# A change to a kernel

A Trainium2 kernel in raw Bass for eight cores. Each change is traced through the code before it is run; then its result is given, and at the end why.

## The inputs

From the reference program:

~~~python
kernel_name = 'mk_vit_tower_d4_tok_img256_r4_0267ca'
~~~

The reference program's inputs, by name, type and shape, before any split over the cores:

~~~text
x: float32 [2, 64, 128, 64]
L0_tok_W: float32 [64, 1152]
L0_attn_W: float32 [64, 64]
L0_ffn_gate_w: float32 [64, 16]
L0_ffn_gate_b: float32 [16]
L0_ffn_w1: float32 [16, 64, 128]
L0_ffn_w2: float32 [16, 64, 128]
L0_ffn_w3: float32 [16, 128, 64]
L1_attn_ln1_g: float32 [64]
L1_attn_ln1_b: float32 [64]
L1_attn_qkv_w: float32 [64, 192]
L1_attn_qkv_b: float32 [192]
L1_attn_bias_table: float32 [1023]
L1_attn_scale: float32 []
L1_attn_proj_w: float32 [64, 64]
L1_attn_proj_b: float32 [64]
L1_attn_ln2_g: float32 [64]
L1_attn_ln2_b: float32 [64]
L1_ffn_router_w: float32 [8, 64]
L1_ffn_w1: float32 [8, 64, 64]
L1_ffn_b1: float32 [8, 64]
L1_ffn_w2: float32 [8, 64, 64]
L1_ffn_b2: float32 [8, 64]
L2_attn_Wq: float32 [4, 64, 64]
L2_attn_Wk: float32 [4, 64, 64]
L2_attn_Wv: float32 [4, 64, 64]
L2_attn_Wo: float32 [4, 64, 64]
L2_attn_bo: float32 [4, 64]
L2_attn_ln1_g: float32 [4, 64]
L2_attn_ln1_b: float32 [4, 64]
L2_attn_W1: float32 [4, 64, 256]
L2_attn_b1: float32 [4, 256]
L2_attn_W2: float32 [4, 256, 64]
L2_attn_b2: float32 [4, 64]
L2_attn_ln2_g: float32 [4, 64]
L2_attn_ln2_b: float32 [4, 64]
L2_ffn_router_w1: float32 [64, 32]
L2_ffn_router_b1: float32 [32]
L2_ffn_router_w2: float32 [32, 6]
L2_ffn_router_b2: float32 [6]
L2_ffn_expert_w1: float32 [6, 64, 64]
L2_ffn_expert_b1: float32 [6, 64]
L2_ffn_expert_w2: float32 [6, 64, 64]
L2_ffn_expert_b2: float32 [6, 64]
L2_ffn_expert_w3: float32 [6, 64, 64]
L2_ffn_expert_b3: float32 [6, 64]
L3_attn_WQ: float32 [64, 512]
L3_attn_WK: float32 [64, 512]
L3_attn_WV: float32 [64, 512]
L3_attn_Wout: float32 [512, 64]
L3_attn_bout: float32 [64]
L3_ffn_sW1: float32 [64, 64]
L3_ffn_sb1: float32 [64]
L3_ffn_sW2: float32 [64, 128]
L3_ffn_sb2: float32 [128]
L3_ffn_sW3: float32 [128, 64]
L3_ffn_sb3: float32 [64]
L3_ffn_eW1: float32 [4, 64, 128]
L3_ffn_eb1: float32 [4, 128]
L3_ffn_eW2: float32 [4, 128, 64]
L3_ffn_eb2: float32 [4, 64]
L3_ffn_eW3: float32 [4, 64, 64]
L3_ffn_eb3: float32 [4, 64]
L3_ffn_gW: float32 [64, 4]
L3_ffn_gb: float32 [4]
~~~

## The kernel

This version passes the check below. Parts that the changes do not touch are left out, as marked.

~~~python
from contextlib import ExitStack
import numpy as np
import concourse.bass as bass
from concourse import mybir
F32 = mybir.dt.float32
F32R = mybir.dt.float32r
U32 = mybir.dt.uint32
ACT = mybir.ActivationFunctionType
ALU = mybir.AluOpType
AX = mybir.AxisListType
P = 128
CORES, BATCHES = 8, 2
SHARES = CORES // BATCHES
C, TIME, V = 64, 128, 64
D = 64
# ... lines 16 to 18 left out
NT = N // P
BANK = 512
G = N // BANK
TPG = BANK // P
OWN = N // SHARES
NTO = OWN // P
# ... lines 25 to 31 left out
LAYERS, FF, HEADS2 = 4, 256, 8
# ... lines 33 to 36 left out
HALF = TPG // 2 * P
# ... lines 38 to 128 left out
        self.sem, self.base = nc.alloc_semaphore(name), 0
# ... lines 130 to 133 left out
def wide(ap, n):
    return ap.unsqueeze(2).to_broadcast([ap.shape[0], ap.shape[1], n])
def rows_over(ap, n):
    return ap.unsqueeze(1).to_broadcast([ap.shape[0], n, ap.shape[1]])
class Tower:
# ... lines 139 to 142 left out
    def sb(self, name, shape, dt=F32, ctx=None):
        self.named[name] = self.named.get(name, 0) + 1
        if self.named[name] > 1:
            name = f"{name}_{self.named[name]}"
        return (ctx or self.ctx).enter_context(self.nc.sbuf_tensor(name, shape, dt))
    def counter(self, name):
        if name not in self.counters:
            self.counters[name] = Signal(self.nc, name)
        return self.counters[name]
    def w(self, name):
        return self.w_full[:, self.full[name]]
    def r(self, name):
        return self.w_row[:, self.row[name]]
    def keep_warm(self, bank, products):
        for _ in range(products):
            self.nc.tensor.matmul(self.ps[:, bank, :], self.idle[:, 0:P], self.idle[:, :], start=True, stop=True)
def embed_stage(tw, x, wk, early, full, row):
    nc, h, ps = tw.nc, tw.h, tw.ps
    NB = NPATCH + 1
    PARTS = 2
    NI = NPATCH // 2 // PARTS
    wk_landed, ident_landed, attn_landed = (nc.alloc_semaphore(n) for n in ("wk_landed", "ident_landed", "attn_landed"))
    x_landed = [nc.alloc_semaphore(f"x_landed{b}") for b in range(PARTS)]
    taps_ready, taps_copied, conv_ready, conv_copied, turned = (
        nc.alloc_semaphore("embed_" + n) for n in ("taps_ready", "taps_copied", "conv_ready", "conv_copied", "turned"))
    idle_made = nc.alloc_semaphore("idle_made")
    TAPS, TURN, IDLE = 4, 2, 6
    with ExitStack() as ctx:
# ... lines 171 to 176 left out
        ident = tw.full["ident"]
        block = ctx.enter_context(nc.Block())
        @block.sync
        def _(sp):
            sp.dma_start(wks[:, :], wk).then_inc(wk_landed, 16)
            blocks = x[0].rearrange("c (m u s) v -> u c m (s v)", u=2, s=4)
            first = 2 * NI + 1
            for part, m in enumerate((slice(0, first), slice(first, NPATCH))):
                for u in range(2):
                    rows = xs[64 * u:64 * u + 64]
# ... lines 187 to 191 left out
            sp.dma_start(tw.w_full[:, ident], full[:, ident]).then_inc(ident_landed, 16)
# ... lines 193 to 196 left out
            sp.dma_start(tw.w_full[:, ident.stop:], full[:, ident.stop:]).then_inc(tw.full_landed, 16)
            sp.dma_start(tw.w_row[:, :], row.partition_broadcast(P)).then_inc(tw.row_landed, 16)
        @block.scalar
        def _(act):
# ... lines 201 to 204 left out
            act.wait_ge(turned, 2)
            nc.scalar.copy(h[:, TPG:NT, :].rearrange("p t j -> p (t j)"), ps[:, TURN + 1, 0:TPG * D])
        @block.tensor
        def _(pe):
            pe.wait_ge(wk_landed, 16)
            width = TAP_FEATURES * PATCH // 2
            for n in range(TAP_SETS):
                for u in range(2):
                    dft = wks[:, TAP_SETS * C + u * width:TAP_SETS * C + (u + 1) * width]
                    bank, c = TAPS + n // 5, n % 5 * width
# ... lines 215 to 221 left out
            for b in range(PARTS):
                pe.wait_ge(x_landed[b], 16 * 2 * (b + 1))
                for k in range(8):
                    hh, s = k // 4, k % 4
                    for par in range(2):
                        first = 2 * NI * b + hh + par
# ... lines 228 to 232 left out
            for vhi in range(4):
                mm = nc.tensor.transpose(ps[:, TURN + vhi // 2, vhi % 2 * P:(vhi % 2 + 1) * P],
                                         ht[:, 16 * vhi:16 * vhi + 16, :].rearrange("p v n -> p (v n)"), tw.w("ident"))
                if vhi % 2:
                    mm.then_inc(turned, 1)
        @block.vector
        def _(dve):
# ... lines 240 to 249 left out
            dve.wait_ge(turned, 1)
# ... lines 251 to 258 left out
class Norm:
    def __init__(self, tw, ctx, tpg=TPG, halves=G, twice=False, kind="ln_"):
        self.tw, self.tpg, self.halves, self.twice, self.begun = tw, tpg, halves, twice, 0
        nt = halves * tpg
        self.moments, self.xc = tw.sb("ln_moments", [P, nt, 3], ctx=ctx), tw.sb("ln_xc", [P, nt, D], ctx=ctx)
        self.rstd = tw.sb("ln_rstd", [P, nt], ctx=ctx)
        self.widened = tw.sb("ln_widened", [P, nt], ctx=ctx)
        self.taken, self.eps_added, self.rooted, self.centred, self.gained, self.normed = (
            tw.counter(kind + n) for n in ("taken", "eps_added", "rooted", "centred", "gained", "normed"))
    def half(self, b):
        return slice(self.tpg * b, self.tpg * (b + 1))
    def begin(self, dve, x):
        self.tile_moments(dve, x, 0, 0)
        self.centre(dve, x, 0, 0)
    def begin_root(self, pool):
        self.root(pool, 0, 0)
        self.begun = 1
    def roots(self, pool):
        for b in range(self.begun, self.halves):
            self.root(pool, b, b)
    def tile_moments(self, dve, x, b, n):
# ... lines 280 to 289 stand in the diff
        t = self.half(b)
        dve.wait_ge(self.taken.sem, self.taken(n + 1))
        self.tw.nc.vector.tensor_scalar(self.widened[:, t], self.moments[:, t, 2], by / D, more, ALU.mult, ALU.add)\
            .then_inc(self.eps_added.sem, 1)
    def root(self, pool, b, n):
        t = self.half(b)
        pool.wait_ge(self.eps_added.sem, self.eps_added(n + 1))
# ... lines 297 to 305 stand in the diff
        dve.wait_ge(self.centred.sem, self.centred(n + 1))
        nc.vector.tensor_tensor(self.xc[:, t, :], self.xc[:, t, :], rows_over(gamma, self.tpg), ALU.mult)\
            .then_inc(self.gained.sem, 1)
    def scale(self, dve, y, b, n, gained=False, copies=None):
        nc, t = self.tw.nc, self.half(b)
        ready = self.gained if gained else self.centred
        dve.wait_ge(ready.sem, ready(n + 1))
        dve.wait_ge(self.rooted.sem, self.rooted(n + 1))
        if copies:
            shape = [P, self.tpg, copies, D]
            ins = nc.vector.tensor_tensor(y[:, t], self.xc[:, t, :].unsqueeze(2).to_broadcast(shape),
                                          self.rstd[:, t].unsqueeze(2).unsqueeze(3).to_broadcast(shape), ALU.mult)
        else:
            ins = nc.vector.tensor_tensor(y[:, t, :], self.xc[:, t, :], wide(self.rstd[:, t], D), ALU.mult)
        ins.then_inc(self.normed.sem, 1)
    def keep_warm(self, pe, bank, first, products, early=False):
        self.tw.keep_warm(bank, products)
        for s, n in ((self.taken, 1), (self.taken, self.halves), (self.normed, 1))[:2 if early else 3]:
            pe.wait_ge(s.sem, s(first + n))
            self.tw.keep_warm(bank, products)
    def rows(self, dve, x, b_first):
# ... lines 327 to 333 left out
def norm_stage(tw, src, affine=None, keep=None, router=None, load=None, norm=None, warm=3, own=False):
    nc = tw.nc
    turned, xt_copied, xt_last = tw.counter("ln_turned"), tw.counter("ln_xt_copied"), tw.counter("ln_xt_last")
    IDLE = 1
    with ExitStack() as ctx:
        norm = norm or (Norm(tw, ctx, NTO, 1) if own else Norm(tw, ctx))
        H = norm.halves
        COLS = NTO * P if own else TPG // 2 * P
# ... lines 342 to 355 left out
        def _(dve):
# ... lines 357 to 359 left out
            dve.wait_ge(turned.sem, turned(H))
            last, source = tw.xt[:, COLS * (H - 1):COLS * H], tw.ps[:, H - 1, 0:COLS]
            if affine:
                ins = nc.vector.tensor_scalar(last, source, affine[0], affine[1], ALU.mult, ALU.add)
            else:
                ins = nc.vector.tensor_copy(last, source)
            ins.then_inc(xt_last.sem, 1)
# ... lines 367 to 369 left out
        def _(act):
            for g in range(H - 1):
                act.wait_ge(turned.sem, turned(g + 1))
                dst, source = tw.xt[:, COLS * g:COLS * (g + 1)], tw.ps[:, g, 0:COLS]
                if affine:
                    ins = nc.scalar.activation(dst, source, ACT.Identity, bias=affine[1], scale=affine[0])
                else:
                    ins = nc.scalar.copy(dst, source)
                ins.then_inc(xt_copied.sem, 1)
# ... lines 379 to 386 left out
        def _(pe):
            norm.keep_warm(pe, IDLE, 0, warm, True)
            for i in range(H):
                pe.wait_ge(norm.normed.sem, norm.normed(i + 1))
                for k in range(COLS // P):
                    mm = nc.tensor.transpose(tw.ps[:, i, k * P:(k + 1) * P], pair_of(COLS // P * i + k), tw.w("ident"))
                mm.then_inc(turned.sem, 1)
            if router:
                for g in range(H):
                    if g < H - 1:
                        pe.wait_ge(xt_copied.sem, xt_copied(g + 1))
# ... lines 398 to 410 left out
def attention_stage(tw, name, groups, QT, scale, query, keys, value, post, bias_strips, finish, out, beside=None,
                    behind=None, following=None, warm=0):
    nc, ps = tw.nc, tw.ps
    UG = 2 * QT
    NG = len(groups)
    U = UG * NG
    KPU = NT // UG
    Q = QT * P
# ... lines 419 to 421 left out
        tw.counter(x) for x in ("o_ready", "o_copied", "y_ready", "y_scaled", "inv_ready", "y_added"))
    unscaled = tw.counter("s_unscaled")
    S_BANK, T_BANK, O_BANK = 0, 4, 6
    n_add = 2 if finish != "store" else 0
    with ExitStack() as ctx:
# ... lines 427 to 489 left out
        def _(act):
            for i in range(U + 2 * UG + 5):
# ... lines 492 to 513 left out
                if s == 0 and 0 <= g < NG:
# ... lines 515 to 517 left out
                    nc.scalar.copy(o_sb[:, g % 2, :], ps[:, O_BANK + g % 2, 0:Q]).then_inc(o_copied.sem, 1)
        @block.vector
        def _(dve):
            for i in range(U + 2 * UG + 5):
# ... lines 522 to 565 left out
                if s == 0 and 0 <= g < NG:
# ... lines 567 to 570 left out
                    rows = ps[:, O_BANK + g % 2, 0:Q].rearrange("p (n e) -> p n e", n=UG)
                    if finish == "store":
                        for j in range(2):
                            ins = nc.vector.tensor_tensor(
                                out(g, j), ps[:, O_BANK + g % 2, 0:Q].rearrange("p (n j e) -> p n j e", n=QT, j=2)[:, :, j],
                                wide(inv[:, g, :, j], D), ALU.mult)
                        ins.then_inc(y_scaled.sem, 1)
# ... lines 578 to 607 left out
def project_stage(tw, queries, keys=None, values=None):
    nc, ps, xt = tw.nc, tw.ps, tw.xt
    q_made, q_even, q_odd, k_made, k_even, k_odd, v_made, v_copied = (
        tw.counter("pj_" + x) for x in ("q_made", "q_even", "q_odd", "k_made", "k_even", "k_odd", "v_made", "v_copied"))
    HALF = TPG // 2 * P
    wq, qb, qt = queries
    with ExitStack() as ctx:
        block = ctx.enter_context(nc.Block())
        @block.tensor
        def _(pe):
            for b in range(G):
                cols = slice(HALF * b, HALF * (b + 1))
# ... lines 620 to 641 left out
        def _(act):
            for b in range(G):
                cols = slice(HALF * b, HALF * (b + 1))
# ... lines 645 to 647 left out
                if keys:
                    act.wait_ge(k_made.sem, k_made(b + 1))
                    nc.scalar.activation(keys[2][0:D, cols], ps[0:D, 4 + 2 * b, 0:HALF], ACT.Identity,
                                         bias=keys[1][0:D]).then_inc(k_even.sem, 1)
        @block.vector
        def _(dve):
            for b in range(G):
                cols = slice(HALF * b, HALF * (b + 1))
                dve.wait_ge(q_made.sem, q_made(b + 1))
                if not keys:
                    nc.vector.tensor_copy(qt[:, 1, cols], ps[:, 2 * b + 1, 0:HALF]).then_inc(q_odd.sem, 1)
                    continue
                nc.vector.tensor_scalar(qt[:, 1, cols], ps[:, 2 * b + 1, 0:HALF], qb, None, ALU.add).then_inc(q_odd.sem, 1)
# ... lines 661 to 663 left out
            if values:
                dve.wait_ge(v_made.sem, v_made(1))
                for r in range(2):
                    ins = nc.vector.tensor_tensor(values[2][:, r:NT:2, :],
                                                  ps[:, r, 0:NT // 2 * D].rearrange("p (k d) -> p k d", d=D),
                                                  rows_over(values[1], NT // 2), ALU.add)
                ins.then_inc(v_copied.sem, 1)
# ... lines 671 to 678 left out
def own_project_stage(tw, a, qt, value_weights, vt):
    nc, ps, xt = tw.nc, tw.ps, tw.xt
# ... lines 681 to 684 left out
    with ExitStack() as ctx:
# ... lines 686 to 704 left out
        def _(act):
# ... lines 706 to 709 left out
            for t in range(0, NT, 2):
                act.wait_ge(v_made.sem, v_made(t + 1))
                nc.scalar.copy(vt[:, t, :], ps[:, (4 + t) % 8, :]).then_inc(v_even.sem, 1)
# ... lines 713 to 726 left out
class Router:
    def __init__(self, tw, experts, gate, bias, second_softmax, selectors, ups, next_func=None, hidden=None, own=False):
        self.tw, self.E, self.gate, self.bias, self.second = tw, experts, gate, bias, second_softmax
        self.selectors, self.ups, self.next_func, self.hidden = selectors, ups, next_func, hidden
        self.own, self.halves, self.tpg = own, 1 if own else G, NTO if own else TPG
        self.nt, self.w = self.halves * self.tpg, self.tpg * P
        self.made, self.step, self.ex, self.turned, self.cleared = (
            tw.counter(x) for x in ("rt_made", "rt_step", "rt_exp", "rt_turned", "rt_cleared"))
        self.hidden_made, self.hidden_kept = tw.counter("rt_hidden_made"), tw.counter("rt_hidden_kept")
        self.GAP = 3
        self.TURN = 5
# ... lines 738 to 742 left out
        tw, E, nt = self.tw, self.E, self.nt
# ... lines 744 to 757 left out
        self.both = tw.sb("rt_both", [P, nt, E], ctx=ctx)
# ... lines 759 to 764 left out
        tw, E = self.tw, self.E
# ... lines 766 to 770 left out
    def score(self, pe, g):
        nc, tw, E = self.tw.nc, self.tw, self.E
        if self.hidden:
            cols = slice(g * HALF, (g + 1) * HALF)
# ... lines 775 to 793 left out
    def keep_warm(self, pe, products):
        for step in range(1, self.LAST - 1, 2):
            pe.wait_ge(self.step.sem, self.after(step, self.halves - 1))
            self.tw.keep_warm(4, products)
    def turn(self, pe):
        nc, tw = self.tw.nc, self.tw
        for g in range(self.halves):
# ... lines 801 to 804 left out
            mm.then_inc(self.turned.sem, 1)
    def exponentials(self, act):
        nc, tw = self.tw.nc, self.tw
        def half(b):
            return slice(self.tpg * b, self.tpg * (b + 1))
# ... lines 810 to 827 left out
        for g in range(1, self.halves, 2):
            act.wait_ge(self.turned.sem, self.turned(g + 1))
# ... lines 830 to 835 left out
    def choose(self, dve):
        nc, tw, E = self.tw.nc, self.tw, self.E
        def half(b):
            return slice(self.tpg * b, self.tpg * (b + 1))
        def tiles(b):
            return range(self.tpg * b, self.tpg * (b + 1))
        lg, top, idx, idf, wt, hit, c2, both, cp = (self.lg, self.top, self.idx, self.idf, self.wt, self.hit, self.c2,
                                                    self.both, self.cp)
# ... lines 844 to 846 left out
        def done(b, ins):
            taken[b] += 1
            ins.then_inc(self.step.sem, 1)
            return taken[b]
        dve.wait_ge(self.cleared.sem, self.cleared(2))
        for b in range(self.halves):
# ... lines 853 to 855 left out
            else:
                bias = self.bias.unsqueeze(1).unsqueeze(1).to_broadcast([P, self.tpg // 2, 2, E])
                done(b, nc.vector.tensor_tensor(self.by_pair(lg[:, half(b), 0:E]), self.logits(b), bias, ALU.add))
        for b in range(self.halves):
            wait_step(b, 1)
            for t in tiles(b):
                ins = nc.vector.max(top[:, t, :], lg[:, t, :])
# ... lines 863 to 873 left out
        for b in range(self.halves):
            for t in tiles(b):
                ins = nc.vector.max_index(idx[:, t, :], top[:, t, :], lg[:, t, :])
# ... lines 877 to 907 left out
        for b in range(self.halves):
            wait_step(b, hits + 3)
            for k in range(2):
                ins = nc.vector.tensor_tensor(c2[:, half(b), k], hit[:, half(b), k], wide(wt[:, half(b), k], E), ALU.mult)
# ... lines 912 to 922 left out
        for g in range(0, self.halves, 2):
            dve.wait_ge(self.turned.sem, self.turned(g + 1))
# ... lines 925 to 934 left out
class SwigluUps:
    def __init__(self, tw, ctx):
        self.tw, self.ahead = tw, 1
# ... lines 938 to 940 left out
    def products(self, pe, e):
        nc, tw = self.tw.nc, self.tw
        for bank, name, taken, made in ((0, "l0_w1", self.silu, self.up), (2, "l0_w2", self.gated, self.up2)):
            first = tw.early_lay[name].start + e * H0
# ... lines 945 to 958 left out
def spread_weights(tw, selector, done):
    for r in range(2):
        mm = tw.nc.tensor.matmul(tw.ps[:, 4 + r, :], selector, tw.ct.rearrange("p (k r c) -> p r k c", r=2, c=P)[:, r],
                                 start=True, stop=True)
    mm.then_inc(done.sem, 1)
class PairUps:
    def __init__(self, tw, ctx, pairs, w1, b1, func, two_layers):
        self.tw, self.pairs, self.w1, self.b1, self.func, self.two_layers = tw, pairs, w1, b1, func, two_layers
# ... lines 967 to 971 left out
    def bank(self, u):
        return 2 * (u % self.ahead)
    def products(self, pe, u):
        nc, tw = self.tw.nc, self.tw
# ... lines 976 to 981 left out
    def activate(self, act, u):
# ... lines 983 to 985 left out
        self.tw.nc.scalar.activation(self.hidden[:, u % 2, :], tw_banks(self.tw, self.bank(u)), self.func,
                                     bias=self.b1(u)).then_inc(self.act1.sem, 1)
class OwnUps:
    def __init__(self, tw, ctx, pairs, w1, b1, func, shared):
        self.tw, self.pairs, self.w1, self.b1, self.func, self.shared = tw, pairs, w1, b1, func, shared
# ... lines 991 to 998 left out
        nc, tw = self.tw.nc, self.tw
# ... lines 1000 to 1007 left out
    def activate(self, act, u):
# ... lines 1009 to 1011 left out
        for k, b in enumerate([self.shared["b1"]] if self.is_shared(u) else self.b1(u)):
            ins = self.tw.nc.scalar.activation(self.hidden[:, u % 2, k, :], self.tw.ps[:, 2 * (u % 2) + k, 0:self.width],
                                               self.func, bias=b)
        ins.then_inc(self.act1.sem, 1)
def sums_out(tw, act, yt, down, downs, y_copied):
    act.wait_ge(down.sem, down(downs))
    for b in range(G):
        cols = slice(TPG // 2 * P * b, TPG // 2 * P * (b + 1))
        tw.nc.scalar.copy(yt[:, cols], tw.ps[:, 6, cols]).then_inc(y_copied.sem, 1)
def swiglu_experts_stage(tw, h, ups, later, following):
    nc, ps = tw.nc, tw.ps
# ... lines 1023 to 1025 left out
    Y = 6
    FINAL = (7, 0)
    with ExitStack() as ctx:
# ... lines 1029 to 1058 left out
                    mm = nc.tensor.transpose(ps[:, FINAL[b], k * P:(k + 1) * P], yt[:, c:c + P], tw.w("ident"))
# ... lines 1060 to 1066 left out
        def _(dve):
# ... lines 1068 to 1078 left out
            for b in range(G):
# ... lines 1080 to 1083 left out
                rows = h[:, TPG * b:TPG * b + TPG, :]
# ... lines 1085 to 1090 left out
def pair_experts_stage(tw, h, ups, mid, w3, b3, extra, following):
    nc, ps = tw.nc, tw.ps
    U = ups.pairs
# ... lines 1094 to 1096 left out
    MID, Y = 2, 6
    FINAL = (7, 0)
    with ExitStack() as ctx:
# ... lines 1100 to 1126 left out
                    nc.tensor.matmul(ps[:, FINAL[b], 0:TPG * D], tw.w("ident"),
                                     rows[:, TPG * b:TPG * b + TPG, :].rearrange("p t d -> p (t d)"),
                                     start=(n == 0), stop=False)
# ... lines 1130 to 1160 left out
                    mm = nc.tensor.matmul(ps[:, FINAL[b], k * P:(k + 1) * P], yt[:, c:c + P], tw.w("ident"),
                                          start=False, stop=(k == TPG // 2 - 1))
                mm.then_inc(y_ready.sem, 1)
        @block.scalar
        def _(act):
            for u in range(U):
                if u >= ups.ahead:
                    ups.activate(act, u)
                if mid is not None:
# ... lines 1170 to 1172 left out
                    nc.scalar.activation(a2[:, u % 2, :], tw_banks(tw, MID), ACT.Relu, bias=mid[1](u)).then_inc(act2.sem, 1)
            sums_out(tw, act, yt, down, U, y_copied)
        @block.vector
        def _(dve):
# ... lines 1177 to 1186 left out
            for b in range(G):
# ... lines 1188 to 1191 left out
                nc.vector.tensor_copy(h[:, TPG * b:TPG * b + TPG, :],
                                      ps[:, FINAL[b], 0:TPG * D].rearrange("p (k d) -> p k d", d=D)).then_inc(y_added.sem, 1)
# ... lines 1194 to 1204 left out
def own_experts_stage(tw, h, ups, mid, w3, b3, extra):
    nc, ps = tw.nc, tw.ps
    pairs, shared, is_shared, NS, W = ups.pairs, ups.shared, ups.is_shared, ups.units, ups.width
    U, groups, tpg = NS, 1, NTO
# ... lines 1209 to 1211 left out
    Y, HIDS = 6, 4
    with ExitStack() as ctx:
# ... lines 1214 to 1220 left out
        def _(pe):
            for i in range(U + 4):
# ... lines 1223 to 1233 left out
                        mm = nc.tensor.matmul(ps[:, MID, 0:W], shared["w2"], a1[:, u % 2, 0, :], start=True, stop=True)
# ... lines 1235 to 1249 left out
                if 0 <= u < U and not is_shared(u):
                    t, q = u // NS, u % NS
                    cols = slice(t * W, (t + 1) * W)
                    if u >= 1:
                        pe.wait_ge(hid_ready.sem, hid_ready(u))
                    nc.tensor.matmul(ps[:, SPREAD, 0:W],
                                     tw.sel64[:, 2 * q:2 * q + 2, :].rearrange("p a b -> p (a b)"),
                                     tw.ct[:, cols], start=True, stop=True).then_inc(tw.spread_ready.sem, 1)
                t = (i - 3) // NS - 1
                if (i - 3) % NS == 0 and 0 <= t < groups:
                    pe.wait_ge(y_copied.sem, y_copied(t + 1))
                    for k in range(tpg):
                        dst = ps[:, Y + t % 2, k * D:(k + 1) * D]
# ... lines 1263 to 1267 left out
        def _(act):
            for i in range(U + 4):
# ... lines 1270 to 1279 left out
                if (i - 2) % NS == 0 and 0 <= t < groups:
                    act.wait_ge(down.sem, down(NS * (t + 1)))
                    nc.scalar.copy(yt[:, t % 2, :], ps[:, Y + t % 2, 0:W]).then_inc(y_copied.sem, 1)
        @block.vector
        def _(dve):
            for i in range(U + 5):
# ... lines 1286 to 1299 left out
                if (i - 4) % NS == 0 and 0 <= t < groups:
                    rows = h[:, tpg * t:tpg * t + tpg, :]
                    nc.vector.tensor_tensor(rows, rows, extra, ALU.add).then_inc(y_kept.sem, 1)
                    dve.wait_ge(y_kept.sem, y_kept(t + 1))
                    dve.wait_ge(y_ready.sem, y_ready(t + 1))
                    nc.vector.tensor_tensor(rows, rows, ps[:, Y + t % 2, 0:tpg * D].rearrange("p (k d) -> p k d", d=D),
# ... lines 1306 to 1311 left out
    for s in (y_copied, y_ready, y_added):
        s.passed(groups)
    y_kept.passed(groups)
def encoder_layers_stage(tw, x, h, matrices, norm, following):
    nc, ps = tw.nc, tw.ps
    DH = D // HEADS2
# ... lines 1318 to 1325 stand in the diff
        tw.counter("en_" + s) for s in ("qv_made", "values_copied", "q_max", "q_less", "q_exp", "q_sum", "q_inv",
                                        "q_normed", "q_turned", "q_copied"))
    ctx_made, ctx_masked, k_inv, cw_made, cw_first, cw_second, y_made, cleared, k_sum = (
        tw.counter("en_" + s) for s in ("ctx_made", "ctx_masked", "k_inv", "cw_made", "cw_first", "cw_second", "y_made",
                                        "cleared", "k_sum"))
    h_added = tw.counter("en_h_added")
    once_widened, once_rooted, x_made = (tw.counter("en_" + s) for s in ("once_widened", "once_rooted", "x_made"))
# ... lines 1333 to 1338 stand in the diff
        return slice(HALF * b, HALF * (b + 1))
    def row(r):
        return slice(D * r, D * r + D)
    def weights(name):
        return tw.mid[:, tw.mid_lay[name]]
    def queries_values(b, c):
        return ps[:, QV + 2 * b:QV + 2 * b + 2, 0:HALF].rearrange("p r (k c e) -> p r k c e", k=KP, c=2)[:, :, :, c]
    def over_head(ap):
        return ap.unsqueeze(2).to_broadcast([P, HD, DH])
    with ExitStack() as ctx:
        sb = lambda name, shape: tw.sb("en_" + name, shape, ctx=ctx)
        normed = sb("normed", [P, NT, D])
        ek, ekt, values = sb("ek", [P, 2, BANK]), sb("ekt", [P, 2, NT // 2, D]), sb("values", [P, G, 2, KP, D])
        qc, qe = (sb(s, [P, G, HD, DH]) for s in ("qc", "qe"))
        qn = sb("qn", [P, NT, D])
        qt = sb("qt", [P, G, KP, P])
        qmx, qsm, qiv = (sb(s, [P, G, HD]) for s in ("qmx", "qsm", "qiv"))
        km, kn, ks, kt, ki = sb("km", [P, 1]), sb("kn", [P, 1]), sb("ks", [P, 2]), sb("kt", [P, 1]), sb("ki", [P, 1])
        cms = sb("cm", [D, 2, D])
# ... lines 1358 to 1389 stand in the diff
                    for b in range(G):
                        norm.scale(dve, normed, b, b)
                if which:
                    dve.wait_ge(turned.sem, turned(n + 2))
                    nc.vector.tensor_scalar(tw.xt[:, cols(1)], ps[:, TURN + 1, 0:HALF], tw.w("l2_ln_g")[:, m:m + 1],
                                            tw.w("l2_ln_b")[:, m:m + 1], ALU.mult, ALU.add).then_inc(xt_second.sem, 1)
                    continue
                r = G * layer
                def query_max(b):
                    dve.wait_ge(qv_made.sem, qv_made(r + b + 1))
                    nc.vector.reduce_max(qmx[:, b, :].rearrange("p (r k h) -> p r k h", r=2, k=KP),
                                         queries_values(b, 0).rearrange("p r k (h d) -> p r k h d", d=DH), AX.X)\
                        .then_inc(q_max.sem, 1)
                def query_less(b):
                    dve.wait_ge(q_max.sem, q_max(r + b + 1))
                    for par in range(2):
                        part = slice(par * HD // 2, (par + 1) * HD // 2)
                        ins = nc.vector.tensor_tensor(
# ... lines 1408 to 1410 left out
                    ins.then_inc(q_less.sem, 1)
# ... lines 1412 to 1414 left out
                nc.vector.tensor_reduce(km[:, :], tw_banks(tw, KEYS), AX.X, ALU.max, negate=True).then_inc(k_max.sem, 1)
                dve.wait_ge(k_max.sem, k_max(layer + 1))
# ... lines 1417 to 1419 left out
                for b in range(G):
                    ins = nc.vector.tensor_copy(values[:, b], queries_values(b, 1))
                ins.then_inc(values_copied.sem, 1)
# ... lines 1423 to 1432 left out
                dve.wait_ge(ctx_made.sem, ctx_made(layer + 1))
                nc.vector.tensor_tensor(cms[:, :, :], rows_over(ps[0:D, CTX, 0:D], 2),
                                        rows_over(tw.w("head_mask")[0:D, 0:D], 2), ALU.mult).then_inc(ctx_masked.sem, 1)
                dve.wait_ge(k_sum.sem, k_sum(layer + 1))
                nc.vector.reciprocal(ki[:, :], kt[:, :]).then_inc(k_inv.sem, 1)
                dve.wait_ge(cw_made.sem, cw_made(layer + 1))
                if layer == 0:
# ... lines 1440 to 1448 stand in the diff
                    following.begin(dve, h)
        @block.scalar
# ... lines 1451 to 1468 stand in the diff
                            act.wait_ge(up_made.sem, up_made(2 * (r + b) + c + 1))
                            nc.scalar.activation(hid[:, b, c], ps[:, UPS[b][c]:UPS[b][c] + 2, 0:HALF], ACT.Gelu,
                                                 bias=tw.w("l2_b1")[:, 2 * layer + c:2 * layer + c + 1])\
                                .then_inc(gelu_made.sem, 1)
                    continue
                copy_xt(m, 1)
                act.wait_ge(k_neg.sem, k_neg(layer + 1))
                for par in range(2):
                    nc.scalar.activation(ek[:, par, :], ps[:, KEYS + par, :], ACT.Exp, bias=kn[:, :], scale=scale,
                                         accum_out=ks[:, par:par + 1]).then_inc(k_exp.sem, 1)
                for par in range(2):
                    act.wait_ge(k_turned.sem, k_turned(r + par + 1))
                    nc.scalar.copy(ekt[:, par].rearrange("p k d -> p (k d)"), ps[:, TURN + par, 0:NT // 2 * D])\
                        .then_inc(k_copied.sem, 1)
                    query_exponentials(r + par, par)
                def copy_queries(b):
                    act.wait_ge(q_turned.sem, q_turned(r + b + 1))
                    nc.scalar.activation(qt[:, b].rearrange("p k c -> p (k c)"), ps[:, TURN + b, 0:HALF],
                                         ACT.Identity, scale=ki[:, :]).then_inc(q_copied.sem, 1)
                act.wait_ge(k_inv.sem, k_inv(layer + 1))
                copy_queries(0)
                act.wait_ge(cw_made.sem, cw_made(layer + 1))
                if layer == 0:
                    act.wait_ge(cleared.sem, cleared(1))
                nc.scalar.copy(cw_block[D:P, D:P], ps[D:P, CTX, 2 * D:3 * D]).then_inc(cw_second.sem, 1)
                copy_queries(1)
# ... lines 1495 to 1500 stand in the diff
            pool.wait_ge(once_widened.sem, once_widened(1))
            pool.tensor_tensor(once_rstd[:, :], once[:, :], tw.minus_half[:, :], ALU.pow).then_inc(once_rooted.sem, 1)
            pool.wait_ge(once_rooted.sem, once_rooted(1))
            for b in range(G):
                pool.wait_ge(norm.centred.sem, norm.centred(b + 1))
                pool.tensor_tensor(x[:, tiles(b), :], norm.xc[:, tiles(b), :], wide(once_rstd[:, tiles(b)], D), ALU.mult)\
                    .then_inc(x_made.sem, 1)
            for m in range(2 * LAYERS):
                layer, which = m // 2, m % 2
# ... lines 1510 to 1523 stand in the diff
                        part = slice(par * HD // 2, (par + 1) * HD // 2)
                        ins = pool.tensor_tensor(
                            qn[:, TPG * b + par:TPG * (b + 1):2, :].rearrange("p k (h d) -> p k h d", d=DH),
                            qe[:, b, part, :].rearrange("p (k h) d -> p k h d", k=KP),
                            over_head(qiv[:, b, :])[:, part, :].rearrange("p (k h) d -> p k h d", k=KP), ALU.mult)
                    ins.then_inc(q_normed.sem, 1)
            following.begin_root(pool)
        @block.tensor
        def _(pe):
            def turn(m, b):
# ... lines 1534 to 1542 stand in the diff
                    pe.wait_ge(xt_copied.sem, xt_copied(3 * layer + b + 1))
                    for par in range(2):
                        mm = nc.tensor.matmul(ps[:, KEYS + par, cols(b)], weights(f"l2_k{layer}")[row(par)],
                                              tw.xt[row(par), cols(b)], start=True, stop=True)
                    mm.then_inc(k_made.sem, 1)
                def make_queries_values(b):
                    for k in range(KP):
                        c = HALF * b + k * P
                        for par in range(2):
                            mm = nc.tensor.matmul(ps[:, QV + 2 * b + par, k * P:(k + 1) * P], tw.xt[row(par), c:c + P],
                                                  weights(f"l2_qv{layer}")[row(par)], start=True, stop=True)
                    mm.then_inc(qv_made.sem, 1)
                norm.keep_warm(pe, WARM, 2 * r, 1, True)
                turn(2 * layer, 0)
                tw.keep_warm(WARM, 2)
                make_keys(0)
                make_queries_values(0)
                turn(2 * layer, 1)
                tw.keep_warm(WARM, 1)
                make_keys(1)
                make_queries_values(1)
                tw.keep_warm(TURN, 5)
                for par in range(2):
                    pe.wait_ge(k_exp.sem, k_exp(r + par + 1))
                    for k in range(NT // 2):
                        mm = nc.tensor.transpose(ps[:, TURN + par, k * D:(k + 1) * D], ek[0:D, par, k * P:(k + 1) * P],
                                                 tw.w("ident")[0:D, 0:D])
                    mm.then_inc(k_turned.sem, 1)
                for par in range(2):
                    pe.wait_ge(k_copied.sem, k_copied(r + par + 1))
                    if par == 0:
                        pe.wait_ge(values_copied.sem, values_copied(layer + 1))
                    for k in range(NT // 2):
# ... lines 1576 to 1582 stand in the diff
                        t = TPG * b + 2 * k
                        mm = nc.tensor.transpose(ps[:, TURN + b, k * P:(k + 1) * P],
                                                 qn[:, t:t + 2, :].rearrange("p t d -> p (t d)"), tw.w("ident"))
                    mm.then_inc(q_turned.sem, 1)
                turn_queries(0)
                pe.wait_ge(ctx_masked.sem, ctx_masked(layer + 1))
                nc.tensor.matmul(ps[:, CTX, 2 * D:3 * D], cms[:, :, :].rearrange("p k d -> p (k d)"),
                                 tw.w(f"l2_wo{layer}")[0:D, :], start=True, stop=True).then_inc(cw_made.sem, 1)
                turn_queries(1)
                for b in range(G):
                    if b == 0:
                        pe.wait_ge(cw_first.sem, cw_first(layer + 1))
                        pe.wait_ge(cw_second.sem, cw_second(layer + 1))
# ... lines 1596 to 1602 stand in the diff
                    matrices.products(pe)
                norm.keep_warm(pe, WARM, 2 * r + G, 3, True)
                def make_hidden(b, c):
                    for par in range(2):
                        mm = nc.tensor.matmul(ps[:, UPS[b][c] + par, 0:HALF], w1[row(par), c * P:(c + 1) * P],
                                              tw.xt[row(par), cols(b)], start=True, stop=True)
                    mm.then_inc(up_made.sem, 1)
                turn(2 * layer + 1, 0)
                tw.keep_warm(WARM, 1)
                pe.wait_ge(xt_copied.sem, xt_copied(3 * layer + 3))
                if layer == 0:
                    matrices.wait_taken(pe)
                make_hidden(0, 0)
                make_hidden(0, 1)
# ... lines 1617 to 1632 stand in the diff
    def __init__(self, tw, ctx, x, scale, shift, gamma, beta, h):
        self.tw, self.x, self.scale, self.shift, self.gamma, self.beta, self.h = tw, x, scale, shift, gamma, beta, h
        self.norm = Norm(tw, ctx, kind="br_ln_")
        self.shifted, self.beta_added, self.h_added = (tw.counter("br_" + x) for x in ("shifted", "beta_added", "h_added"))
    def half(self, g):
        return slice(TPG * g, TPG * (g + 1))
    def finish(self, dve, g, made):
        nc, norm, t, x, h = self.tw.nc, self.norm, self.half(g), self.x, self.h
        dve.wait_ge(made.sem, made(g + 1))
        nc.vector.scalar_tensor_tensor(out=x[:, t, :], in0=x[:, t, :], scalar=self.scale,
                                       in1=rows_over(self.shift, TPG), op0=ALU.mult, op1=ALU.add)\
# ... lines 1644 to 1646 left out
        norm.centre(dve, x, g, g)
        norm.gain(dve, self.gamma, g, g)
        norm.scale(dve, x, g, g, gained=True)
# ... lines 1650 to 1662 left out
        self.tw, self.qk, self.a = tw, qk, a
# ... lines 1664 to 1680 left out
def vit_tower_kernel(nc, x, wk, early, mid, late, full, row, toeplitz, qk, out):
    with ExitStack() as ctx:
        tw = Tower(nc, ctx)
        tw.ps = ctx.enter_context(nc.psum_tensor("ps", [P, 8, BANK], F32))
        h = tw.h = tw.sb("h", [P, NT, D])
        tw.xt = tw.sb("xt", [P, BANK])
        tw.w_full = tw.sb("w_full", [P, tw.full.n])
        tw.w_row = tw.sb("w_row", [P, tw.row.n])
        tw.idle = tw.sb("idle", [P, BANK], F32R)
        tw.minus_half = tw.sb("minus_half", [P, NT])
        tw.mid = tw.sb("mid", [P, tw.mid_lay.n])
        tw.late = tw.sb("late", [P, tw.late_lay.n])
        tw.early_landed, tw.full_landed, tw.row_landed, tw.later_landed, tw.strips_landed, tw.out_landed = (
            nc.alloc_semaphore(name) for name in ("early_landed", "full_landed", "row_landed", "later_landed",
                                                  "strips_landed", "out_landed"))
        tw.spread_ready = tw.counter("xp_spread")
        tw.bias_added = nc.alloc_semaphore("bias_added")
        tw.qk_landed = nc.alloc_semaphore("qk_landed")
        a3 = tw.sb("a3", [P, HEADS, P])
        tw.xn = tw.sb("xn", [P, NT, D])
# ... lines 1701 to 1772 left out
        with ExitStack() as l3:
# ... lines 1774 to 1777 left out
            def add_bias(pool):
                pool.tensor_tensor(h[:, 0:NTO, :], h[:, 0:NTO, :], rows_over(tw.r("l3_bout"), NTO), ALU.add)\
                    .then_inc(tw.bias_added, 1)
                pool.wait_ge(tw.bias_added, 1)
# ... lines 1782 to 1840 left out
def lay_out(i):
# ... lines 1842 to 1897 left out
    rows = {"l0_gate_b": i["L0_ffn_gate_b"], "l1_vb": qkvb[2 * D:], "l1_scale": i["L1_attn_scale"].reshape(1),
# ... lines 1899 to 1916 left out
def kernel(**inputs):
# ... lines 1918 to 1922 left out
    for core in range(CORES):
        which, share = divmod(core, SHARES)
# ... lines 1925 to 1934 left out
~~~

## The check

Each version is built for the chip and then run in the instruction-level simulator with its race detector on. The run must end, and the outputs must be finite and agree with the reference within bounds. A version can fail by a data race, a semaphore race, a deadlock, NaN or inf, wrong values, a read of memory that it has not written, or a refusal by the build. The simulator fills memory that was never written with NaN and refuses most reads of bytes that still belong to an earlier tile.

## Change 1, to the kernel above

~~~diff
--- before.py
+++ after.py
@@ -280,10 +280,12 @@
         self.take(x, b)
         self.join(dve, b, n)
     def take(self, x, b):
-        nc = self.tw.nc
-        for t in range(self.tpg * b, self.tpg * (b + 1), 2):
-            ins = nc.vector.bn_stats(self.moments[:, t:t + 2, :].rearrange("p t s -> p (t s)"),
-                                     x[:, t:t + 2, :].rearrange("p t d -> p d t"))
+        self.take_rows(x[:, self.half(b), :], b)
+    def take_rows(self, rows, b):
+        nc, first = self.tw.nc, self.tpg * b
+        for t in range(0, self.tpg, 2):
+            ins = nc.vector.bn_stats(self.moments[:, first + t:first + t + 2, :].rearrange("p t s -> p (t s)"),
+                                     rows[:, t:t + 2, :].rearrange("p t d -> p d t"))
         ins.then_inc(self.taken.sem, 1)
     def join(self, dve, b, n):
         by, more = (1.0 + EPS, EPS * EPS) if self.twice and n < self.halves else (1.0, EPS)
@@ -297,9 +299,11 @@
         pool.tensor_tensor(self.rstd[:, t], self.widened[:, t], self.tw.minus_half[:, t], ALU.pow)\
             .then_inc(self.rooted.sem, 1)
     def centre(self, dve, x, b, n):
+        self.centre_rows(dve, x[:, self.half(b), :], b, n)
+    def centre_rows(self, dve, rows, b, n):
         nc, t = self.tw.nc, self.half(b)
         dve.wait_ge(self.taken.sem, self.taken(n + 1))
-        nc.vector.tensor_tensor(self.xc[:, t, :], x[:, t, :], wide(self.moments[:, t, 1], D), ALU.subtract)\
+        nc.vector.tensor_tensor(self.xc[:, t, :], rows, wide(self.moments[:, t, 1], D), ALU.subtract)\
             .then_inc(self.centred.sem, 1)
     def gain(self, dve, gamma, b, n):
         nc, t = self.tw.nc, self.half(b)
@@ -1318,8 +1322,8 @@
     scale = float(DH) ** -0.25
     HD = TPG * HEADS2
     KP = TPG // 2
-    turned, xt_copied, xt_second, x_added, bias_added = (
-        tw.counter("en_" + s) for s in ("turned", "xt_copied", "xt_second", "x_added", "bias_added"))
+    turned, xt_copied, xt_second, x_kept = (tw.counter("en_" + s) for s in ("turned", "xt_copied", "xt_second", "x_kept"))
+    ones_made = tw.counter("en_ones_made")
     k_made, k_max, k_neg, k_exp, k_turned, k_copied = (
         tw.counter("en_" + s) for s in ("k_made", "k_max", "k_neg", "k_exp", "k_turned", "k_copied"))
     qv_made, values_copied, q_max, q_less, q_exp, q_sum, q_inv, q_normed, q_turned, q_copied = (
@@ -1333,6 +1337,13 @@
     up_made, gelu_made, out_made = (tw.counter("en_" + s) for s in ("up_made", "gelu_made", "out_made"))
     TURN, KEYS, QV, CTX, OUT, WARM = 0, 2, 4, 2, 0, 7
     UPS = ((2, 4), (6, 2))
+    def turn_bank(m, b):
+        return TURN + b if m % 2 else QV + 2 * b
+    def sum_rows(m, b):
+        bank = OUT + b if m % 2 else QV + 2 * b
+        return ps[:, bank, 0:TPG * D].rearrange("p (t d) -> p t d", d=D)
+    def sum_made(m, b):
+        return (out_made if m % 2 else y_made)(G * (m // 2) + b + 1)
     def tiles(b):
         return slice(TPG * b, TPG * (b + 1))
     def cols(b):
@@ -1358,32 +1369,26 @@
         cw_block = sb("cw_block", [P, P])
         hid = sb("hid", [P, G, 2, 2, HALF])
         table = sb("table", [P, 1])
+        ones = sb("ones", [1, P])
         once, once_rstd = sb("once", [P, NT]), sb("once_rstd", [P, NT])
         block = ctx.enter_context(nc.Block())
         @block.vector
         def _(dve):
-            def add_into_x(m, b):
-                done, bank = (out_made, OUT + b) if m % 2 else (y_made, QV + 2 * b)
-                dve.wait_ge(done.sem, done(G * (m // 2) + b + 1))
-                dve.wait_ge(bias_added.sem, bias_added(G * m + b + 1))
-                nc.vector.tensor_tensor(x[:, tiles(b), :], x[:, tiles(b), :],
-                                        ps[:, bank, 0:TPG * D].rearrange("p (t d) -> p t d", d=D), ALU.add)\
-                    .then_inc(x_added.sem, 1)
             def take(m, b):
-                add_into_x(m - 1, b)
-                dve.wait_ge(x_added.sem, x_added(G * (m - 1) + b + 1))
-                norm.take(x, b)
+                done = out_made if (m - 1) % 2 else y_made
+                dve.wait_ge(done.sem, sum_made(m - 1, b))
+                norm.take_rows(sum_rows(m - 1, b), b)
             for m in range(2 * LAYERS):
                 layer, which = m // 2, m % 2
                 n = G * m
                 if m:
                     take(m, 0)
                     norm.join(dve, 0, n)
-                    norm.centre(dve, x, 0, n)
+                    norm.centre_rows(dve, sum_rows(m - 1, 0), 0, n)
                     take(m, 1)
+                    norm.join(dve, 1, n + 1)
                     norm.scale(dve, normed, 0, n)
-                    norm.join(dve, 1, n + 1)
-                    norm.centre(dve, x, 1, n + 1)
+                    norm.centre_rows(dve, sum_rows(m - 1, 1), 1, n + 1)
                     norm.scale(dve, normed, 1, n + 1)
                 else:
                     norm.rows(dve, h, 0)
@@ -1440,9 +1445,8 @@
                     dve.wait_ge(cleared.sem, cleared(1))
                 nc.vector.tensor_copy(cw_block[0:D, 0:D], ps[0:D, CTX, 2 * D:3 * D]).then_inc(cw_first.sem, 1)
             for b in range(G):
-                add_into_x(2 * LAYERS - 1, b)
-                dve.wait_ge(x_added.sem, x_added(G * (2 * LAYERS - 1) + b + 1))
-                nc.vector.tensor_tensor(h[:, tiles(b), :], h[:, tiles(b), :], x[:, tiles(b), :], ALU.add)\
+                dve.wait_ge(out_made.sem, sum_made(2 * LAYERS - 1, b))
+                nc.vector.tensor_tensor(h[:, tiles(b), :], h[:, tiles(b), :], sum_rows(2 * LAYERS - 1, b), ALU.add)\
                     .then_inc(h_added.sem, 1)
                 if b == 0:
                     dve.wait_ge(h_added.sem, h_added(1))
@@ -1451,18 +1455,25 @@
         def _(act):
             def copy_xt(m, b):
                 act.wait_ge(turned.sem, turned(G * m + b + 1))
-                nc.scalar.activation(tw.xt[:, cols(b)], ps[:, TURN + b, 0:HALF], ACT.Identity, bias=tw.w("l2_ln_b")[:, m:m + 1],
+                nc.scalar.activation(tw.xt[:, cols(b)], ps[:, turn_bank(m, b), 0:HALF], ACT.Identity, bias=tw.w("l2_ln_b")[:, m:m + 1],
                                      scale=tw.w("l2_ln_g")[:, m:m + 1]).then_inc(xt_copied.sem, 1)
             def query_exponentials(n, b):
                 act.wait_ge(q_less.sem, q_less(n + 1))
                 nc.scalar.activation(qe[:, b], qc[:, b], ACT.Exp, scale=scale).then_inc(q_exp.sem, 1)
+            def keep_x(m, b):
+                act.wait_ge(norm.centred.sem, norm.centred(G * m + b + 1))
+                nc.scalar.copy(x[:, tiles(b), :], sum_rows(m - 1, b)).then_inc(x_kept.sem, 1)
             for m in range(2 * LAYERS):
                 layer, which = m // 2, m % 2
                 r = G * layer
                 nc.scalar.activation(table[:, :], tw.minus_half[:, 0:1], ACT.Gelu if which else ACT.Exp)
                 if m == 1:
                     matrices.keep(act)
+                if m:
+                    keep_x(m, 0)
                 copy_xt(m, 0)
+                if m:
+                    keep_x(m, 1)
                 if which:
                     for b in range(G):
                         for c in range(2):
@@ -1495,6 +1506,7 @@
         @block.gpsimd
         def _(pool):
             pool.memset(cw_block[:, :], 0.0).then_inc(cleared.sem, 1)
+            pool.memset(ones[:, :], 1.0).then_inc(ones_made.sem, 1)
             norm.roots(pool)
             pool.wait_ge(norm.taken.sem, norm.taken(G))
             pool.tensor_scalar(once[:, :], norm.moments[:, :, 2], 1.0 / D, EPS, ALU.mult, ALU.add).then_inc(once_widened.sem, 1)
@@ -1510,14 +1522,6 @@
                 n = G * m
                 for b in range(G if m else 0):
                     norm.root(pool, b, n + b)
-                for b in range(G):
-                    if m:
-                        pool.wait_ge(norm.centred.sem, norm.centred(n + b + 1))
-                    else:
-                        pool.wait_ge(x_made.sem, x_made(b + 1))
-                    bias = tw.r(f"l2_b2{layer}" if which else f"l2_bo{layer}")
-                    pool.tensor_tensor(x[:, tiles(b), :], x[:, tiles(b), :], rows_over(bias, TPG), ALU.add)\
-                        .then_inc(bias_added.sem, 1)
                 for b in range(0 if which else G):
                     pool.wait_ge(q_inv.sem, q_inv(G * layer + b + 1))
                     for par in range(2):
@@ -1534,9 +1538,19 @@
                 pe.wait_ge(norm.normed.sem, norm.normed(G * m + b + 1))
                 for k in range(KP):
                     t = TPG * b + 2 * k
-                    mm = nc.tensor.transpose(ps[:, TURN + b, k * P:(k + 1) * P],
+                    mm = nc.tensor.transpose(ps[:, turn_bank(m, b), k * P:(k + 1) * P],
                                              normed[:, t:t + 2, :].rearrange("p t d -> p (t d)"), tw.w("ident"))
                 mm.then_inc(turned.sem, 1)
+            def carry(m, b):
+                if m:
+                    pe.wait_ge(x_kept.sem, x_kept(G * (m - 1) + b + 1))
+                else:
+                    pe.wait_ge(x_made.sem, x_made(b + 1))
+                dst = sum_rows(m, b)
+                bias = tw.r(f"l2_b2{m // 2}" if m % 2 else f"l2_bo{m // 2}")
+                nc.tensor.matmul(dst.rearrange("p t d -> p (t d)"), tw.w("ident"), x[:, tiles(b), :].rearrange("p t d -> p (t d)"),
+                                 start=True, stop=False)
+                nc.tensor.matmul(dst, ones[:, :], rows_over(bias[0:1, :], TPG), start=False, stop=False)
             for layer in range(LAYERS):
                 r = G * layer
                 def make_keys(b):
@@ -1576,7 +1590,10 @@
                         mm = nc.tensor.matmul(ps[0:D, CTX, 0:D], values[:, k // KP, par, k % KP, :], ekt[:, par, k, :],
                                               start=(par == 0 and k == 0), stop=(par == 1 and k == NT // 2 - 1))
                 mm.then_inc(ctx_made.sem, 1)
-                tw.keep_warm(KEYS + 1, 3)
+                if layer == 0:
+                    pe.wait_ge(ones_made.sem, ones_made(1))
+                for b in range(G):
+                    carry(2 * layer, b)
                 def turn_queries(b):
                     pe.wait_ge(q_normed.sem, q_normed(r + b + 1))
                     for k in range(KP):
@@ -1596,7 +1613,7 @@
                     pe.wait_ge(q_copied.sem, q_copied(r + b + 1))
                     for k in range(KP):
                         mm = nc.tensor.matmul(ps[:, QV + 2 * b, k * P:(k + 1) * P], qt[:, b, k, :], cw_block[:, :],
-                                              start=True, stop=True)
+                                              start=False, stop=(k == KP - 1))
                     mm.then_inc(y_made.sem, 1)
                 w1, w2 = weights(f"l2_w1{layer}"), tw.w(f"l2_w2{layer}")
                 if layer == 0:
@@ -1617,16 +1634,20 @@
                 turn(2 * layer + 1, 1)
                 tw.keep_warm(WARM, 1)
                 pe.wait_ge(xt_second.sem, xt_second(layer + 1))
+                pe.wait_ge(x_kept.sem, x_kept(G * 2 * layer + 2))
                 make_hidden(1, 0)
                 pe.wait_ge(gelu_made.sem, gelu_made(2 * r + 1))
                 make_hidden(1, 1)
+                for b in range(G):
+                    carry(2 * layer + 1, b)
                 for b in range(G):
                     pe.wait_ge(gelu_made.sem, gelu_made(2 * (r + b) + 2))
                     for t in range(TPG):
                         for c in range(2):
                             mm = nc.tensor.matmul(ps[:, OUT + b, t * D:(t + 1) * D],
                                                   hid[:, b, c, t % 2, t // 2 * P:(t // 2 + 1) * P],
-                                                  w2[:, c * D:(c + 1) * D], start=(c == 0), stop=(c == 1))
+                                                  w2[:, c * D:(c + 1) * D], start=False,
+                                                  stop=(t == TPG - 1 and c == 1))
                     mm.then_inc(out_made.sem, 1)
     norm.passed(2 * LAYERS * G)
 class NormedBranch:
~~~

### Trace

1. Hunks in order.
- `take` delegates to `take_rows`; `centre` delegates to `centre_rows` (moments, xc).
- Counters `x_added`, `bias_added` become `x_kept`, `ones_made`.
- `turn_bank`: odd m uses banks 0, 1; even m uses 4, 6. `sum_rows`: odd m in 0, 1; even m in 4, 6. `sum_made` gives the matching count.
- `ones` [1, P] is added.
- DVE reads the sums from PSUM; `join(1)` moves ahead of `scale(0)`.
- The final h add reads PSUM.
- ACT gains `keep_x` (PSUM to x).
- Pool gains a memset of `ones` and loses the bias adds with their waits on `centred` and `x_made`.
- PE gains `carry` (x and bias into PSUM), loses three warm products in bank 3, and the y and out matmuls become start=False.

2. Indices of `take_rows`. With TPG=4, b=1: first=4, t=0,2, so moments 4:6 and 6:8, rows 0:2 and 2:4 of the half. The old code used t=4,6 on x. Same elements. `centre_rows` receives the half already sliced, [P,4,64]. `bn_stats` and the subtract each have one PSUM input, which VectorE allows.

3. Counts. `sum_made(m-1,b)`: m=1 gives y_made(1), (2); m=2 gives out_made(1), (2); m=7 gives y_made(7), (8); the final add uses out_made(7), (8). PE makes two of each per layer. `x_kept` gets two per m from 1 to 7, 14 in all. `carry(m,b)` waits 2(m-1)+b+1: m=1 gives 1, 2; m=4 gives 7, 8; m=7 gives 13, 14. `make_hidden(1,0)` waits 4*layer+2, which is both keeps of m=2*layer+1. All agree.

4. Is the accumulation sound? In `carry`, `lhsT=ident`, `rhs=x` flat, 256 columns, start=True: this clears the bank's bits and writes x, setting bits on columns 0:256. Next comes ones [1,128] against bias [1,4,64], K=1 on partition 0 on both sides, adding the bias to each row. The y matmuls cover k*128 for k=0,1, where column (2k+par)*64+d is x's tile order. The out matmuls cover t*64 for t=0..3. Between the even carry and y, PE writes banks 0, 1 (`turn_queries`) and 2 (`cw`). Between the odd carry and out, it writes none of 0, 1. So no `first_mm` reaches the open group. `pair_experts_stage` has the same shape of group: a wide start, narrow accumulations, one last stop.

5. Banks at odd m. Sums sit in 4 and 6, transposes go to 0 and 1. `make_hidden(0,1)` overwrites 4, 5. Could ACT still be reading 4? PE waited for xt_copied(3*layer+3), incremented by `copy_xt(m,0)`, which ACT runs after `keep_x(m,0)`; ScalarE is strict FIFO, and this code already takes the last instruction's increment to cover earlier ones. DVE's read of 4 precedes `normed`, on which the transpose waited. `make_hidden(1,0)` overwrites 6, 7; the explicit `x_kept` wait covers it. Bank 7 warm products miss bank 6.

6. Odd carry writes 0 and 1. Bank 0 was read by `copy_xt(m,0)`, bank 1 by DVE's xt_second from TURN+1; PE waited for both before. ACT's gelus read 2, 4, 6 and their neighbours, no conflict.

7. Banks at even m≥2. Sums sit in 0 and 1, transposes go to 4 and 6. Old occupants of 4 to 7 were the hidden products; the out matmuls waited for all gelus. `make_queries_values(0)` overwrites 4 after `make_keys(0)` waited for xt_copied(3*layer+1); b=1 likewise for 6. `tw.keep_warm(TURN, 5)` overwrites bank 0: xt_copied(3*layer+2) follows both `keep_x` calls on ACT, so the sums have been read. The ek transposes into 1 are covered by the same wait.

8. Even carry writes 4 and 6, earlier than y used to. Their readers are `query_max`, `query_less` and the values copy on DVE. PE waited for `values_copied(layer+1)` before the context products. Is `query_less(1)` ahead of the values copy? `query_less(0)` is covered through ACT: k_copied(r+2) comes after query_exponentials(r, 0), which waits for q_less. For b=1 the calls stand in left-out lines. This is an open dependence; nothing printed puts b=1's read after the copy.

9. ACT against DVE in one bank: `keep_x(m,b)` waits for centred(2m+b+1). After that DVE moves to the other bank, and for b=1 has finished both. DVE reads bank 4 while PE writes y into 6, and 0 while PE writes 1. Different banks.

10. The removed waits. Pool's m=0 work reads xc and moments; DVE used to be held by `bias_added` before rewriting them. Now DVE's take(1,0) waits for y_made(1), and PE issued both layer-0 carries before y, each waiting for x_made(b+1). Thus x_made(2), which follows Pool's reads of `once_rstd` and xc, is behind y_made(1). Closed.

11. WAR on x. `keep_x(m,b)` writes after centred, after sum_made(m-1), after the carry that read x. The carry reads x after x_kept. No other printed reader in this stage remains; the final add takes the PSUM sum, which already holds x and bias. Whether later code needs x itself is in left-out lines.

12. The reordered join. Order is take0, join0, centre0, take1, join1, scale0, centre1, scale1. `eps_added` still rises n+1, n+2, and Pool roots b=0 then 1. scale0 waits rooted(n+1), already fed by join0. Each half of widened and rstd is rewritten only after its previous scale, through y or out. No cycle.

13. Deadlock along ACT: keep_x(m,1) needs centre(1), which needs scale(0), which needs Pool's root(0) and PE's second sum. PE issues both sums before `turn`; Pool has left its q loop by then. PE's turn(m,0) needs only scale0. At m=1 `matrices.keep` comes before keep_x, and its products follow y on PE. The banks of those products are left out, but they already had to spare 4 and 6 while y was being read.

14. New names. `ones` is memset on Pool before `ones_made`; PE waits in layer 0 before the first carry. Bias rows came through `tw.r` before, with the same names; PE reads partition 0 of w_row, whose landing belongs to an earlier block. `ones` costs 512 bytes per partition. Two counters go and two come.

15. Weighing: no printed line yields a fault. The riskiest new access is the even carry into bank 6 against query_less(1), which is closed by `values_copied` only if the query reads come first in the unseen DVE order. Counts, values and banks elsewhere hold. The forecast is a pass.

Verdict before the run: it passes the check (chance of passing: 82 in 100).

### Result

The version passed the check. It also gave the right result on a Trainium2 chip.

## Why change 1 passed

A near version failed with a data race:

~~~text
PsumBankConflict: PSUM bank conflict (core 0): PE WRITE(ps) and the earlier Activation READ(ps) both use PSUM bank 6, partitions 0-31, and nothing orders them: the earlier instruction is Activation instruction #107 and engine PE is only synchronized with Activation instructions through #106.
Prior Instruction I-2229 : ACT TensorCopy wait:S[ln_centred]>=12 out=[dt.float32@x2_set+256:[[512, 128], [1, 256]]] in=[dt.float32@ps_set+3072:[[4096, 128], [1, 256]]]  update:S[en_x_kept]++1
[cut]
~~~

From that version to this one:

~~~diff
--- before.py
+++ after.py
@@ -1635,4 +1635,5 @@
                 tw.keep_warm(WARM, 1)
                 pe.wait_ge(xt_second.sem, xt_second(layer + 1))
+                pe.wait_ge(x_kept.sem, x_kept(G * 2 * layer + 2))
                 make_hidden(1, 0)
                 pe.wait_ge(gelu_made.sem, gelu_made(2 * r + 1))
~~~

The most exposed place is bank 6 in the odd half of each layer. `sum_rows(m - 1, 1)` leaves the attention sum there, and ACT's `keep_x(m, 1)` copies it to x. PE then overwrites banks 6 and 7 in `make_hidden(1, 0)`, since `UPS` is `((2, 4), (6, 2))`.

PE's older waits do not reach that copy. `xt_copied(3 * layer + 3)` comes from `copy_xt(m, 0)`, which ACT issues just before `keep_x(m, 1)`. `xt_second` comes from DVE, which waits for `turned`, not for ACT's copy. The added `pe.wait_ge(x_kept.sem, x_kept(G * 2 * layer + 2))` is exactly the count after both keeps of m = 2*layer+1: two per m, so 4*layer+2.

The near version differs only by lacking this line. Its message shows an ACT copy reading `ps_set+3072`, which is 6 × 512, bank 6, and incrementing `en_x_kept`. It is Activation #107, while PE is synchronized only through #106, which by the printed order on ACT is `copy_xt(m, 0)`. The printed part of the message does not name the PE instruction, but the added wait alone removes the fault, and the first PE write to bank 6 after it is `make_hidden(1, 0)`.

The deciding rule comes from the PSUM page and the message: two engines' accesses to one bank and quadrant need an order, reads included. The accumulation also holds: no `start=True` product reaches a carried bank between `carry` and the last narrow product.

The trace in hindsight. Step 5 decided it: "`make_hidden(1,0)` overwrites 6, 7; the explicit `x_kept` wait covers it", with step 3 giving the count 4*layer+2. Step 15 ranked the even carry against `query_less(1)` as the riskiest access; the near run shows the exposed one was bank 6 under `make_hidden(1, 0)`. Step 8 rested on left-out DVE lines and stayed open; the simulator's pass shows that those reads are ordered before the carry, though not by which line. Step 13 guessed at the banks of the `matrices` products, and step 11 left later readers of x unseen; the passing check reports no fault in either.

To carry over. When a sum stays in PSUM and another engine copies it out later, find the next PE write to that bank and check that its waits reach the copy itself, not just the instruction before it on that engine's queue.
